# A change to a kernel

A Trainium2 kernel in raw Bass. Each change is traced through the code before it is run; then its result is given, and at the end why.

## The inputs

From the reference program:

~~~python
kernel_name = 'mk_decoder_preln_d1_seqx_r2_9893c3'
~~~

The reference program's inputs, by name, type and shape:

~~~text
x: float32 [8, 512, 512]
ctx_1024: float32 [8, 512, 512]
L0_attn_queries: float32 [4, 128, 512]
L0_attn_combiners: float32 [4, 512, 128]
L0_xattn_Wq: float32 [512, 512]
L0_xattn_bq: float32 [512]
L0_xattn_Wk: float32 [512, 512]
L0_xattn_bk: float32 [512]
L0_xattn_Wv: float32 [512, 512]
L0_xattn_bv: float32 [512]
L0_ffn_router_w: float32 [512, 16]
L0_ffn_router_b: float32 [16]
L0_ffn_w_gate: float32 [16, 512, 704]
L0_ffn_w_up: float32 [16, 512, 704]
L0_ffn_w_down: float32 [16, 704, 512]
L0_ffn_sw_gate: float32 [512, 704]
L0_ffn_sw_up: float32 [512, 704]
L0_ffn_sw_down: float32 [704, 512]
~~~

## The kernel

This version passes the check below. Parts that the changes do not touch are left out, as marked.

~~~python
from contextlib import ExitStack
import concourse.bass as bass
from concourse import mybir
F32 = mybir.dt.float32
F32R = mybir.dt.float32r
BF16 = mybir.dt.bfloat16
I32 = mybir.dt.int32
U32 = mybir.dt.uint32
U16 = mybir.dt.uint16
ALU = mybir.AluOpType
ACT = mybir.ActivationFunctionType
AX_X = mybir.AxisListType.X
P = 128
B, S, D = 8, 512, 512
NT = S // P
NC = D // P
H = NC
N = B * S
E, K, F = 16, 2, 704
# ... lines 20 to 31 left out
XS = 3
def three_pass(pe, out, parts, ready=None):
    last = None
    for c, (lh, ll, rh, rl) in enumerate(parts):
        if ready is not None:
            ready(c)
        for i, (left, right) in enumerate([(lh, rh), (lh, rl), (ll, rh)]):
            last = pe.matmul(out, left, right, start=(c == 0 and i == 0), stop=(c == len(parts) - 1 and i == 2))
    return last
def build(nc, a):
# ... lines 42 to 47 stand in the diff
        base, _ = nc.bump_sbuf(ROWS * D * 4)
        placed = []
        def at(row, shape, dt=F32):
            placed.append(row)
            return nc.alloc_sbuf_tensor_at(f"buffer{len(placed)}", [P] + shape, dt, offset=base + int(row * D * 4))
        shared = {
            "ident": sb("ident", [P, P], F32),
# ... lines 55 to 60 stand in the diff
        phase2(nc, ctx, a, Y, shared, at, attn)
# ... lines 62 to 68 stand in the diff
    def sem(name):
# ... lines 70 to 76 stand in the diff
            return range(NT) if b < B - 1 else [0, 1]
        return [LATE[name]] if name in LATE else []
    LAST_Q = (6, 7, 0, 1)
    def bank_of(step, b, i=0):
        return ps[LAST_Q[i] if (step, b) == ("Q", B - 1) else BANK[step][i]]
    s_mm = {k: ctx.enter_context(nc.semaphore(f"s_mm_{k}")) for k in BANK}
    s_ev = {k: ctx.enter_context(nc.semaphore(f"s_ev_{k}")) for k in BANK}
    def filled(eng, step, b, i=0):
        eng.wait_ge(s_mm[step], len(BANK[step]) * b + i + 1)
    def drained(eng, step, b, i=0):
        if 0 <= b < B:
            eng.wait_ge(s_ev[step], len(BANK[step]) * b + i + 1)
    WH, WL = at(22, [NC, D], F32R), at(26, [NC, D], F32R)
    VWH, VWL = at(30, [NC, D], F32R), at(34, [NC, D], F32R)
    QT = at(0, [H, H, P])
    CT = at(4, [H, H * P])
    key_row, bv_all = at(50, [D]), at(51, [D])
    rw = sb("rw", [P, NC, E], F32)
# ... lines 95 to 102 stand in the diff
    pairs = sb("pairs", [P, B, K, NT, 2], F32)
    slot_u = sb("slot_u", [P, B, K, NT], U32)
    magic, flip = sb("magic", [P, NT], I32), sb("flip", [P, NT], I32)
    eps_col = sb("eps_col", [P, 1], F32)
    table_probe = sb("table_probe", [P, 1], F32)
    x = [at(row, [NT, D]) for row in (46, 92, 18)]
    y = at(38, [NT, D])
    xT = at(8, [NC, S])
    mean_row, zeros = at(42, [S]), at(43, [D])
    G = at(12, [H * P])
    M = at(13, [H * P])
    y1h, y1l = at(68, [NC, S], F32R), at(72, [NC, S], F32R)
# ... lines 115 to 120 stand in the diff
    vh, vl = at(76, [NT, D], F32R), at(80, [NT, D], F32R)
    prob = at(88, [NT, S])
    halves_rows = [at(96, [2, D], U16), at(97, [2, D], U16)]
    halves_last = [at(row, [2, D], U16) for row in (38, 39, 48, 49)]
    def halves(b, t):
        return halves_last[t] if b == B - 1 else halves_rows[t % 2]
    TOKEN_PLACE = (0, 1, 0, 2, 1, 2, 1, 2)
    def token_rows(places, shape, dt=F32):
        parts = [at(row, shape, dt) for row in places]
# ... lines 130 to 142 left out
    mean = sb("mean", [P, NT], F32)
# ... lines 144 to 146 left out
    krow, smax, mr, nbias, rsum, rinv = (sb(n, [P, NT], F32) for n in ("krow", "smax", "mr", "nbias", "rsum", "rinv"))
    lg = sb("lg", [P, NT, E], F32)
    lmax, lsum, linv = (sb(n, [P, NT], F32) for n in ("lmax", "lsum", "linv"))
    top = sb("top", [P, NT, 8], F32)
    topi = sb("topi", [P, NT, 8], U32)
    eidx = sb("eidx", [P, NT, K], F32)
    oh = sb("oh", [P, K, NT, E], F32)
    picked = sb("picked", [P, NT, E], BF16)
    count = sb("count", [P, E], BF16)
# ... lines 156 to 167 stand in the diff
    s_qh, s_nb, s_ph = sem("s_qh"), sem("s_nb"), sem("s_ph")
    s_y2, s_base, s_xb = sem("s_y2"), sem("s_base"), sem("s_xb")
    s_stat = [sem(f"s_stat{k}") for k in range(3)]
    s_krow = sem("s_krow")
    s_lg, s_le, s_pick = sem("s_lg"), sem("s_le"), sem("s_pick")
    s_pair, s_empty, s_scat = sem("s_pair"), sem("s_empty"), sem("s_scat")
    s_fill = sem("s_fill")
    s_out, s_yout = sem("s_out"), [sem("s_yout0"), sem("s_yout1")]
    s_turn, s_ttop, s_tlow, s_th, s_tl = (sem(f"s_{k}") for k in ("turn", "ttop", "tlow", "th", "tl"))
    s_halves = sem("s_halves")
    s_zero, s_pad = sem("s_zero"), sem("s_pad")
    s_rw = sem("s_rw")
    s_dve = sem("s_dve")
    s_mean, s_mstored, s_mrow = sem("s_mean"), sem("s_mstored"), sem("s_mrow")
    s_xT, s_centred = sem("s_xT"), sem("s_centred")
    s_cnt = sem("s_cnt")
    def sync(sp):
        def load_x(b):
# ... lines 186 to 230 stand in the diff
            if name == "TURN":
                if b == 0:
                    sp.wait_ge(s_out, 16 * (B - 1))
                    for stored in s_yout:
                        sp.wait_ge(stored, 16 * NT * (B - 1) // 2)
# ... lines 236 to 238 left out
            if name == "STORE":
# ... lines 240 to 242 left out
                sp.dma_start(out[rows, :].rearrange("(t p) d -> p t d", p=P), x[b % XS][:]).then_inc(s_out, 16)
# ... lines 244 to 250 left out
    def gpsimd(pool):
        n_pool = [0]
        def link(ins):
            n_pool[0] += 1
            ins.then_inc(s_pool, 1)
            pool.wait_ge(s_pool, n_pool[0])
# ... lines 257 to 267 left out
        pool.iota(iota_e[:], [[1, E]], 0, 0, True).then_inc(s_const, 1)
# ... lines 269 to 271 left out
        def fill_tables():
            pool.wait_ge(s_zero, 1)
            for dst, dt in ((Y, U16), (out, F32)):
                row = zeros[:].bitcast(dt)
                pool.dma_start(dst[N:N + PAD, :].rearrange("(t p) d -> p t d", p=P),
                               row.unsqueeze(1).to_broadcast([P, PAD // P, row.shape[1]])).then_inc(s_pad, 16)
            pool.memset(slot_list[:, :, 1], 0.0).then_inc(s_empty, 1)
            pool.iota(slot_list[:, :, 0].bitcast(I32), [[0, E], [1, ET]], N, ET).then_inc(s_empty, 1)
            pool.wait_ge(s_empty, 2)
            pool.dma_start(slots.rearrange("(e p t) k -> p e (t k)", e=E, t=ET),
                           slot_list[:].rearrange("p (e t) k -> p e (t k)", e=E)).then_inc(s_fill, 16)
        def step(name, b):
# ... lines 284 to 296 stand in the diff
                                       ALU.subtract).then_inc(s_cl, 1)
            if name == "PV":
                if b == 0:
                    pool.wait_ge(s_pad, 32)
                if b < B - 2:
# ... lines 302 to 304 left out
                for t in range(NT):
                    pool.wait_ge(s_y2, NT * b + t + 1)
                    pool.tensor_tensor(x[b % XS][:, t, :], x[b % XS][:, t, :], y2[:, t, :],
                                       ALU.add).then_inc(s_base, 1)
# ... lines 309 to 311 left out
                for t in range(NT):
                    n = NT * b + t
                    if n >= 2:
                        pool.wait_ge(s_yout[t % 2], 16 * (n // 2))
                    words = y2[:, t, :].bitcast(U16).rearrange("p (d two) -> p d two", two=2)
                    for half in range(2):
                        last = pool.tensor_copy(halves(b, t)[:, half, :], words[:, :, 1 - half])
                    last.then_inc(s_halves, 1)
            if name == "LN1":
                for t in range(NT):
                    pool.wait_ge(s_y1, NT * b + t + 1)
                    pool.tensor_tensor(x[b % XS][:, t, :], x[b % XS][:, t, :], bv_all[:], ALU.add)\
                        .then_inc(s_xb, 1)
            if name == "SCATTER":
                pool.wait_ge(s_pair, 2 * (b + 1))
                if b == 0:
                    pool.wait_ge(s_fill, 16)
                for k in range(K):
                    for t in range(NT):
                        pool.indirect_dma_start(slots[:, :], bass.IndirectOffsetOnAxis(ap=slot_u[:, b, k, t:t + 1], axis=0),
                                                pairs[:, b, k, t, :], None, bounds_check=E * CAP - 1,
                                                oob_is_err=False).then_inc(s_scat, 16)
        return step
    def scalar(act):
        def copy(dst, src):
            return act.activation(dst, src, ACT.Copy)
# ... lines 338 to 347 left out
        def step(name, b):
# ... lines 349 to 353 left out
            if name == "T":
                for q in range(H):
                    filled(act, "T", b, q)
                    bank = bank_of("T", b, q)
                    copy(y[:, q, :], bank[:]).then_inc(s_ev["T"], 1)
            if name == "M":
                filled(act, "M", b)
                bank = bank_of("M", b, 0)
                copy(M[:], bank[:]).then_inc(s_ev["M"], 1)
            if name == "LN1":
                filled(act, "M", b)
# ... lines 365 to 373 stand in the diff
            if name == "INIT":
                for c in range(NC):
                    filled(act, "W", 0, c)
# ... lines 377 to 382 stand in the diff
                    copy(y1h[:, c, :], bank[:]).then_inc(s_y1h, 1)
            if name == "TOK":
                act.wait_ge(s_turn, 16 * NT * (b + 1))
                for t in range(NT):
                    copy(token_halves(b, t)[:, :, :, 1], turned(b, t)[:, 0:NC, :]).then_inc(s_ttop, 1)
                for t in range(NT):
# ... lines 389 to 391 left out
                    copy(th(b)[:, :, cols], tw(b)[:, :, cols]).then_inc(s_th, 1)
            if name == "LP":
                filled(act, "LP", b)
                bank = bank_of("LP", b)
                copy(logits_T[:], bank[0:2 * E, :]).then_inc(s_ev["LP"], 1)
            if name == "L1":
                act.wait_ge(s_lg, b + 1)
                for t in range(NT):
                    act.activation(lg[:, t, :], lg[:, t, :], ACT.Exp, bias=lmax[:, t:t + 1],
                                   accum_out=lsum[:, t:t + 1]).then_inc(s_le, 1)
                act.activation(table_probe[:], eps_col[:], ACT.Silu)
            if name == "Q":
# ... lines 404 to 410 stand in the diff
                bank = bank_of("G", b, 0)
                copy(G[:], bank[:]).then_inc(s_ev["G"], 1)
            if name == "SC":
                for t in range(NT):
                    act.wait_ge(s_nb, NT * b + t + 1)
                    filled(act, "SC", b, t)
                    bank = bank_of("SC", b, t)
                    act.activation(prob[:, t, :], bank[:], ACT.Exp, bias=nbias[:, t:t + 1],
                                         scale=SCALE, accum_out=rsum[:, t:t + 1]).then_inc(s_ev["SC"], 1)
            if name == "PT":
                for c in range(NT):
                    filled(act, "PT", b, c)
                    bank = bank_of("PT", b, c)
                    copy(ph[:, c, :], bank[:]).then_inc(s_ph, 1)
            if name == "C":
                act.wait_ge(s_c, 16 * (b + 1))
                if b >= 1:
                    filled(act, "SC", b - 1, NT - 1)
                for c in range(NC):
                    copy(ch[:, c, :], craw[:, c, :]).then_inc(s_ch, 1)
            for t in value_tiles(name, b):
                filled(act, "V", b, t)
                bank = bank_of("V", b, t)
                copy(vh[:, t, :], bank[:]).then_inc(s_vh, 1)
# ... lines 435 to 437 left out
    def vector(dve):
        n_dve = [0]
        def link(ins):
            n_dve[0] += 1
            ins.then_inc(s_dve, 1)
            dve.wait_ge(s_dve, n_dve[0])
# ... lines 444 to 452 left out
        def statistics(b, t):
            return dve.bn_stats(stats[:, t, :], x[b % XS][:, t, :])
        def deviations(k, b, used, counted=False):
# ... lines 456 to 461 left out
            link(last)
            if k == 0:
                dve.wait_ge(s_mstored, 16 * b)
                dve.tensor_copy(mean[:], mv[:, :, 0]).then_inc(s_mean, 1)
            dve.wait_ge(used, NT * b)
            inverse_deviation(k)
            dve.scalar_tensor_tensor(shift[k][:], mv[:, :, 0], -1.0, rstd[k][:], ALU.mult, ALU.mult)\
# ... lines 469 to 493 stand in the diff
                    dve.wait_ge(s_whi, c + 1)
                    filled(dve, "W", 0, c)
# ... lines 496 to 509 stand in the diff
                dve.wait_ge(s_turn, 16 * NT * (b + 1))
                for t in range(NT):
                    dve.tensor_copy(token_halves(b, t)[:, :, :, 0], turned(b, t)[:, NC:2 * NC, :]).then_inc(s_tlow, 1)
                for t in range(NT):
                    cols = slice(t * P, (t + 1) * P)
# ... lines 515 to 525 stand in the diff
                if b == 1:
                    key_row_ready(0)
                    for t in range(NT):
                        key_row_and_statistics(0, t)
                    key_row_bias()
                deviations(0, b, s_y0, counted=b >= 1)
            if name == "A":
                for t in range(NT):
                    filled(dve, "A", b, t)
                    bank = bank_of("A", b, t)
                    dve.scalar_tensor_tensor(x[b % XS][:, t, :], bank[:], rstd[0][:, t:t + 1], x[b % XS][:, t, :],
                                             ALU.mult, ALU.add).then_inc(s_ev["A"], 1)
# ... lines 538 to 543 stand in the diff
                dve.tensor_tensor(vl[:, t, :], bank[:], vh[:, t, :].bitcast(F32), ALU.subtract)\
                    .then_inc(s_ev["V"], 1)
            if name == "V":
                if b == B - 1:
                    for t in value_tiles(name, b):
# ... lines 549 to 560 left out
            if name == "Y1T":
                for c in range(NC):
                    dve.wait_ge(s_y1h, NC * b + c + 1)
                    filled(dve, "Y1T", b, c)
                    bank = bank_of("Y1T", b, c)
                    dve.tensor_tensor(y1l[:, c, :], bank[:], y1h[:, c, :].bitcast(F32), ALU.subtract)\
                        .then_inc(s_ev["Y1T"], 1)
            if name == "Q":
                for c in range(NC):
# ... lines 570 to 576 stand in the diff
                dve.wait_ge(s_krow, b + 1)
                for t in range(NT):
                    filled(dve, "SC", b, t)
                    bank = bank_of("SC", b, t)
                    link(dve.reduce_max(smax[:, t:t + 1], bank[:], AX_X))
                    link(dve.tensor_tensor(mr[:, t:t + 1], smax[:, t:t + 1], krow[:, t:t + 1], ALU.add))
                    dve.tensor_scalar(nbias[:, t:t + 1], mr[:, t:t + 1], krow[:, t:t + 1], -SCALE,
                                      ALU.subtract, ALU.mult).then_inc(s_nb, 1)
            if name == "PT":
                for c in range(NT):
# ... lines 587 to 589 left out
                    dve.tensor_tensor(pl[:, c, :], bank[:], ph[:, c, :].bitcast(F32), ALU.subtract)\
                        .then_inc(s_ev["PT"], 1)
            if name == "PV":
                drained(dve, "SC", b, NT - 1)
                link(dve.reciprocal(rinv[:], rsum[:]))
                for t in range(NT):
# ... lines 596 to 598 left out
                    dve.scalar_tensor_tensor(x[b % XS][:, t, :], bank[:], rinv[:, t:t + 1],
                                                   x[b % XS][:, t, :], ALU.mult, ALU.add).then_inc(s_ev["PV"], 1)
# ... lines 601 to 603 left out
            if name == "L1":
# ... lines 605 to 607 left out
                dve.tensor_tensor(lg[:], bank[:, :, E:2 * E], lg[:], ALU.add).then_inc(s_ev["LX"], 1)
                drained(dve, "LX", b)
                dve.tensor_reduce(lmax[:], lg[:], AX_X, ALU.max, negate=True).then_inc(s_lg, 1)
            if name == "L2":
# ... lines 612 to 625 left out
                dve.tensor_tensor(picked[:], oh[:, 0], oh[:, 1], ALU.add).then_inc(s_pick, 1)
# ... lines 627 to 632 left out
            if name == "X":
# ... lines 634 to 638 left out
                last.then_inc(s_ev["X"], 1)
                drained(dve, "X", b)
# ... lines 641 to 655 left out
    def tensor(pe):
        def f32_group(out, pairs):
            for i, (left, right) in enumerate(pairs):
                last = pe.matmul(out, left, right, start=(i == 0), stop=(i == len(pairs) - 1))
            return last
        def transposes(step, b, src, c):
# ... lines 662 to 664 left out
            last.then_inc(s_mm[step], 1)
        pe.wait_ge(s_const, 8)
        def scores(b, t):
            cols = slice(t * P, (t + 1) * P)
            ready = (lambda c: drained(pe, "Q", b, c)) if (b, t) == (B - 1, 0) else None
            three_pass(pe, bank_of("SC", b, t)[:], [(qh[:, c, cols], ql[:, c, cols], ch[:, c, :], cl[:, c, :])
                                                    for c in range(NC)], ready).then_inc(s_mm["SC"], 1)
        def step(name, b):
            if name == "INIT":
                for j in range(NC):
                    pe.wait_ge(s_wqk[j], 32)
                    for c in range(NC):
                        last = pe.matmul(bank_of("W", b, c)[:], wq_raw[:, j, c * P:(c + 1) * P], wk_raw[:, j, :],
# ... lines 678 to 694 stand in the diff
                pe.wait_ge(s_cl, NC * (b + 1))
                drained(pe, "PV", b - 1, 3)
                drained(pe, "A", b, 2)
            if name in LATE:
                drained(pe, "Q", b, LATE[name] - 2)
            if name == "V" or name in LATE:
                for t in value_tiles(name, b):
                    cols = slice(t * P, (t + 1) * P)
                    parts = [(ch[:, c, cols], cl[:, c, cols], VWH[:, c, :], VWL[:, c, :]) for c in range(NC)]
# ... lines 704 to 717 stand in the diff
                for c in range(NC):
                    if b < B - 1:
# ... lines 720 to 726 stand in the diff
                drained(pe, "LP", b - 1)
                pe.wait_ge(s_rw, 2)
                products = [(rwp[:, c, :], y[:, c, :]) for c in range(NC) for y in (th(b), tl(b))]
                f32_group(bank_of("LP", b)[0:2 * E, :], products).then_inc(s_mm["LP"], 1)
            if name == "LX":
                drained(pe, "LP", b)
                drained(pe, "X", b - 1)
                for t in range(NT):
                    last = pe.transpose(bank_of("LX", b)[:, t * 2 * E:(t + 1) * 2 * E], logits_T[:, t * P:(t + 1) * P],
                                        ident[0:2 * E, 0:2 * E])
                last.then_inc(s_mm["LX"], 1)
            if name == "G":
                pe.wait_ge(s_y0, NT * (b + 1))
                for q in range(H):
                    cols = slice(q * P, (q + 1) * P)
                    last = f32_group(bank_of("G", b)[:, cols], [(y[:, t, cols], y[:, t, cols]) for t in range(NT)])
                last.then_inc(s_mm["G"], 1)
                if b >= 1:
                    drained(pe, "Q", b - 1, NC - 1)
# ... lines 746 to 753 stand in the diff
                for q in range(H):
                    pe.matmul(bank_of("T", b, q)[:], G[:, q * P:(q + 1) * P], CT[:, q, :],
                              start=True, stop=True).then_inc(s_mm["T"], 1)
            if name == "SC":
# ... lines 758 to 761 left out
            if name == "X":
                pe.wait_ge(s_pick, b + 1)
                drained(pe, "LX", b)
                pe.wait_ge(s_cnt, b)
                for t in range(NT):
                    pairs = [(before[:], picked[:, t, :])] + [(ones[:], picked[:, i, :]) for i in range(t)]
# ... lines 768 to 773 stand in the diff
                    last = f32_group(bank_of("M", b)[:, cols], [(QT[:, h, q, :], y[:, q, cols]) for q in range(H)])
                last.then_inc(s_mm["M"], 1)
            if name == "PT":
                drained(pe, "SC", b, NT - 1)
                drained(pe, "T", b + 1, 3)
                for c in range(NT):
                    transposes("PT", b, prob, c)
            if name == "A":
                drained(pe, "M", b)
                pe.wait_ge(s_centred, NC * (b + 1))
                drained(pe, "SC", b - 1, 3)
                for t in range(NT):
                    if t == NT - 1:
                        drained(pe, "PT", b - 1, 0)
# ... lines 788 to 791 left out
                    last.then_inc(s_mm["A"], 1)
            if name == "PV":
                def probabilities_and_values(c):
                    drained(pe, "PT", b, c)
# ... lines 796 to 798 left out
                else:
                    drained(pe, "PT", b, NT - 1)
                    drained(pe, "V", b, NT - 2)
                for t in range(NT):
                    cols = slice(t * P, (t + 1) * P)
                    ready = probabilities_and_values if (b, t) == (B - 1, 0) else None
                    three_pass(pe, bank_of("PV", b, t)[:], [(ph[:, c, cols], pl[:, c, cols], vh[:, c, :], vl[:, c, :])
                                                            for c in range(NT)], ready).then_inc(s_mm["PV"], 1)
        return step
    return {"sync": sync, "gpsimd": gpsimd, "scalar": scalar, "vector": vector, "tensor": tensor,
            "filled": filled, "drained": drained, "s_cl": s_cl, "s_krow": s_krow, "s_xb": s_xb, "s_base": s_base,
            "s_yout": s_yout, "s_out": s_out, "s_scat": s_scat, "s_turn": s_turn, "s_ttop": s_ttop, "s_tlow": s_tlow,
            "s_tl": s_tl, "th": th, "tl": tl}
def phase2(nc, ctx, a, Y, shared, at, attn):
    out = a["out"]
    slot_list, slots = shared["slot_list"], shared["slots"]
    filled, drained = attn["filled"], attn["drained"]
# ... lines 816 to 819 left out
    def sem(name):
        return ctx.enter_context(nc.semaphore(name))
# ... lines 822 to 838 left out
    s_raw = [sem(f"t_raw{i}") for i in range(RAW)]
    s_wh, s_wl = sem("t_wh"), sem("t_wl")
    s_xg, s_xp, s_xtop, s_xlow = sem("t_xg"), sem("t_xp"), sem("t_xtop"), sem("t_xlow")
    s_xh, s_xl = sem("t_xh"), sem("t_xl")
    s_gu, s_silu, s_ht, s_hh, s_hl = sem("t_gu"), sem("t_silu"), sem("t_ht"), sem("t_hh"), sem("t_hl")
    s_down, s_ost = sem("t_down"), sem("t_ost")
    s_list = sem("t_list")
    s_add = [sem(f"t_add{i}") for i in range(ET)]
# ... lines 847 to 856 left out
    n_chunks = (1 + E) * WC
    FIRST = RING - RAW
    ahead = {"V": [("WEIGHTS", (0, 2))], "Q": [("WEIGHTS", (2, 6)), ("TURN", 0)], "SC": [("WEIGHTS", (6, 8))],
             "V3": [("TOK", 0), ("WEIGHTS", (8, FIRST)), ("TURN", 1)]}
# ... lines 861 to 881 stand in the diff
            if (name, b) == ("A", B - 1):
                order.append(("RAW", 0))
    router = {(0, 1): [("LP", 0)], (0, 2): [("LX", 0), ("L1", 0), ("L2", 0)], (0, 3): [("TOK", 1)], (0, 5): [("X", 0)],
              (1, 0): [("LP", 1), ("TOK", 2)], (1, 1): [("LX", 1), ("L1", 1), ("L2", 1)], (1, 2): [("LP", 2), ("X", 1)],
              (1, 3): [("LX", 2), ("L1", 2), ("L2", 2)], (1, 5): [("X", 2)]}
    scatter_after = {(0, 5): 0, (1, 3): 1, (1, 5): 2}
    for b in range(3, B):
        router.setdefault((b - 1, 0), []).append(("TOK", b))
# ... lines 890 to 893 left out
    def ring_slot_free(eng, n):
        if n < 4:
            filled(eng, "A", B - 1, NT - 1)
        elif n < 6:
            eng.wait_ge(attn["s_cl"], NC * B)
# ... lines 899 to 911 left out
        job, _, _, last = groups[g]
# ... lines 913 to 932 left out
        after = tiles_of[g + 1] if g + 1 < NG and groups[g + 1][0] > 0 else 0
# ... lines 934 to 943 left out
    def sync(sp):
# ... lines 945 to 961 left out
        def load_weights(n):
# ... lines 963 to 967 left out
            sp.dma_start(wraw[n % RAW][:], a["wts"][job, :, i * D:(i + 1) * D]).then_inc(s_raw[n % RAW], 16)
# ... lines 969 to 988 left out
        sp.dma_start(slot_list[:].rearrange("p (e t) k -> p e (t k)", e=E),
                     slots.rearrange("(e p t) k -> p e (t k)", e=E, t=ET)).then_inc(s_list, 16)
# ... lines 991 to 997 left out
    def gpsimd(pool):
        step = attn["gpsimd"](pool)
        def split(n):
            pool.wait_ge(s_wh, n + 1)
            pool.tensor_tensor(wl[n % RING][:], wraw[n % RAW][:], wh[n % RING][:].bitcast(F32),
                               ALU.subtract).then_inc(s_wl, 1)
# ... lines 1004 to 1019 left out
        for g, (job, part, tiles, last) in enumerate(groups):
# ... lines 1021 to 1032 left out
            for t in range(tiles):
                pool.wait_ge(s_ost, tiles_before[g] + t + 1)
                if job == 0:
                    pool.wait_ge(attn["s_out"], 16 * (part + 1))
                    pool.dma_start(out[part * S + t * P:part * S + (t + 1) * P, :], ost[:, t, :],
                                   accum_op=ALU.add).then_inc(s_add[t], 16)
# ... lines 1039 to 1042 left out
                pool.indirect_dma_start(out[:, :], rows_at(part, t), ost[:, t, :], None,
                                        bounds_check=N + PAD - 1, compute_op=ALU.add).then_inc(s_add[t], 16)
# ... lines 1045 to 1048 left out
    def scalar(act):
        step = attn["scalar"](act)
        def copy(dst, src):
            return act.activation(dst, src, ACT.Copy)
        def split(n):
# ... lines 1054 to 1058 left out
            copy(wh[n % RING][:], wraw[n % RAW][:]).then_inc(s_wh, 1)
        def x_top(g, t):
            copy(halves_of(t)[:, :, :, 1], xp[t][:, 0:NC, :]).then_inc(s_xtop, 1)
        def x_hi(g, t):
# ... lines 1063 to 1066 left out
            copy(xh[:, :, cols], xw[:, :, cols]).then_inc(s_xh, 1)
        def h_hi(u):
            g, c, j = units[u]
            first, n = cuts(g)[j]
            act.wait_ge(s_ht, u + 1)
            copy(hh[0:rows_of(c), c, first:first + n], product_of(u)[0:rows_of(c), 0:n]).then_inc(s_hh, 1)
# ... lines 1073 to 1112 left out
    def vector(dve):
# ... lines 1114 to 1122 left out
        def h_lo(u):
            g, c, j = units[u]
            first, n = cuts(g)[j]
# ... lines 1126 to 1128 left out
            dve.tensor_tensor(lo[:, first:first + n], product_of(u)[0:rows, 0:n],
                              hh[0:rows, c, first:first + n].bitcast(F32), ALU.subtract).then_inc(s_hl, 1)
# ... lines 1131 to 1133 left out
        for g, (job, part, _, _) in enumerate(groups):
            for c in range(FC):
                for j, (first, n) in enumerate(cuts(g)):
# ... lines 1137 to 1142 left out
                    dve.tensor_tensor(product_of(u)[0:rows_of(c), 0:n], up_bank[u % 2][rows, 0:n],
                                      silu[u % TMP][0:rows_of(c), 0:n], ALU.mult).then_inc(s_ht, 1)
# ... lines 1145 to 1150 left out
            for what, gx, t in tail(g):
# ... lines 1152 to 1168 left out
                else:
# ... lines 1170 to 1172 left out
                    dve.tensor_scalar(ost[:, t, :], down_bank[n % 2][:], gate, None, ALU.mult).then_inc(s_ost, 1)
# ... lines 1174 to 1230 left out
def kernel(x, ctx_1024, L0_attn_queries, L0_attn_combiners, L0_xattn_Wq, L0_xattn_bq, L0_xattn_Wk, L0_xattn_bk,
# ... lines 1232 to 1247 left out
    c = np.asarray(L0_attn_combiners).reshape(H, H, P, P)
    gate, up, down, sgate, sup, sdown = (np.asarray(w) for w in (
        L0_ffn_w_gate, L0_ffn_w_up, L0_ffn_w_down, L0_ffn_sw_gate, L0_ffn_sw_up, L0_ffn_sw_down))
    arrays = {
        "x": np.asarray(x),
        "xT": np.ascontiguousarray(np.asarray(x).transpose(0, 2, 1)),
        "ctxT": np.ascontiguousarray(np.asarray(ctx_1024).transpose(0, 2, 1)),
        "QT": np.ascontiguousarray(q.transpose(3, 0, 2, 1)),
# ... lines 1256 to 1262 stand in the diff
    }
    nc = bacc.Bacc("TRN2", target_bir_lowering=False, num_devices=1)
    args = {k: nc.dram_tensor(f"in_{k}", v.shape, F32, kind="ExternalInput").ap() for k, v in arrays.items()}
    args["out"] = nc.dram_tensor("out_tokens", (N + PAD, D), F32, kind="ExternalOutput").ap()
    build(nc, args)
    r = run_bass_kernel_spmd(nc, [{f"in_{k}": v for k, v in arrays.items()}], core_ids=[0])
    return r.results[0]["out_tokens"][:N].reshape(B, S, D)
~~~

## The check

Each version is built for the chip and then run in the instruction-level simulator with its race detector on. The run must end, and the outputs must be finite and agree with the reference within bounds. A version can fail by a data race, a semaphore race, a deadlock, NaN or inf, wrong values, a read of memory that it has not written, or a refusal by the build. The simulator fills memory that was never written with NaN and refuses most reads of bytes that still belong to an earlier tile.

## Change 1, to the kernel above

~~~diff
--- before.py
+++ after.py
@@ -42,6 +42,7 @@
     Y = nc.dram_tensor("tokens_normed", (N + PAD, 2 * D), U16, kind="Internal").ap()
     slots = nc.dram_tensor("slots", (E * CAP, 2), F32, kind="Internal").ap()
     means = nc.dram_tensor("means", (B, S), F32, kind="Internal").ap()
+    key_column = nc.dram_tensor("key_row", (D,), F32, kind="Internal").ap()
     with ExitStack() as ctx:
         def sb(name, shape, dt):
             return ctx.enter_context(nc.sbuf_tensor(name, shape, dt))
@@ -55,6 +56,7 @@
             "slot_list": sb("slot_list", [P, NSLOT, 2], F32),
             "slots": slots,
             "means": means,
+            "key_column": key_column,
             "ps": [ctx.enter_context(nc.psum_tensor(f"ps{i}", [P, 512], F32)) for i in range(BANKS)],
         }
         attn = phase1(nc, ctx, a, Y, shared, at)
@@ -62,7 +64,7 @@
 def phase1(nc, ctx, a, Y, shared, at):
     out = a["out"]
     ident, slot_list, slots = shared["ident"], shared["slot_list"], shared["slots"]
-    means = shared["means"]
+    means, key_column = shared["means"], shared["key_column"]
     ps = shared["ps"]
     def sb(name, shape, dt):
         return ctx.enter_context(nc.sbuf_tensor(name, shape, dt))
@@ -70,7 +72,7 @@
         return ctx.enter_context(nc.semaphore(name))
     BANK = {"Y1T": (0, 1, 2, 3), "V": (4, 5, 6, 7), "Q": (4, 5, 6, 7), "G": (1,),
             "T": (6, 7, 0, 1), "SC": (2, 3, 4, 5), "M": (7,), "PT": (0, 1, 2, 3), "A": (5, 6, 7, 0), "PV": (1, 2, 3, 4),
-            "W": (5, 6, 7, 0), "KR": (4,), "QB": (2,), "LP": (6,), "LX": (7,), "X": (7,)}
+            "W": (5, 6, 7, 0), "LP": (6,), "LX": (7,), "X": (7,)}
     LATE = {"V2": 2, "V3": 3}
     def value_tiles(name, b):
         if name == "V":
@@ -95,8 +97,8 @@
     rwp = sb("rwp", [P, NC, 2 * E], F32R)
     logits_T = sb("logits_T", [2 * E, S], F32)
     rb_all = sb("rb_all", [P, E], F32)
-    bias_col = sb("bias_col", [P, 2 * NC], F32)
-    qbias = sb("qbias", [P, 2 * NC + 1], F32)
+    qbias = sb("qbias", [P, NC + 1], F32)
+    key_sums = sb("key_sums", [P, NC], F32)
     before = sb("before", [P, P], BF16)
     ones = sb("ones", [P, P], BF16)
     iota_e = sb("iota_e", [P, E], F32)
@@ -115,6 +117,8 @@
     qh, ql = at(52, [NC, S], F32R), at(56, [NC, S], F32R)
     wk_raw = at(52, [NC, D])
     wq_raw, wv_raw = at(88, [NC, D]), at(84, [NC, D])
+    wq_rows, wk_rows = at(68, [NC, D]), at(72, [NC, D])
+    bk_row, bq_row = at(96, [D]), at(97, [D])
     krow_products = at(56, [NT, D])
     craw = at(14, [NC, S])
     ch, cl = at(60, [NC, S], F32R), at(64, [NC, S], F32R)
@@ -156,12 +160,14 @@
     pos2 = sb("pos2", [P, K, NT, E], F32)
     pos = sb("pos", [P, K, NT], F32)
     slot = sb("slot", [P, K, NT], F32)
-    s_w, s_small = sem("s_w"), sem("s_small")
+    s_CT, s_QT, s_small = sem("s_CT"), sem("s_QT"), sem("s_small")
     s_wqk, s_wv = [sem(f"s_wqk{j}") for j in range(NC)], sem("s_wv")
     s_x = [sem(f"s_x{i}") for i in range(XS)]
     s_c = sem("s_c")
     s_const, s_pool = sem("s_const"), sem("s_pool")
-    s_bkb, s_init, s_wh, s_whi = sem("s_bkb"), sem("s_init"), sem("s_wh"), sem("s_whi")
+    s_wh, s_whi = sem("s_wh"), sem("s_whi")
+    s_wq_rows, s_wk_rows, s_biased, s_summed = (sem(f"s_{k}") for k in ("wq_rows", "wk_rows", "biased", "summed"))
+    s_key_stored, s_key_row = sem("s_key_stored"), sem("s_key_row")
     s_y0, s_y1, s_y1h = sem("s_y0"), sem("s_y1"), sem("s_y1h")
     s_ch, s_cl = sem("s_ch"), sem("s_cl")
     s_vh = sem("s_vh")
@@ -186,45 +192,50 @@
             if b >= XS:
                 sp.wait_ge(s_out, 16 * (b - XS + 1))
             sp.dma_start(x[b % XS][:], a["x"][b].rearrange("(t p) d -> p t d", p=P)).then_inc(s_x[b % XS], 16)
-        def small_loads():
-            for dst, src in ((bias_col[:, 0:NC], a["bq"].rearrange("(c p) -> p c", p=P)),
-                             (bias_col[:, NC:2 * NC], a["bk"].rearrange("(c p) -> p c", p=P)),
-                             (bv_all[:], a["bv"].partition_broadcast(P)),
-                             (rb_all[:], a["rb"].partition_broadcast(P)),
-                             (rw[:], a["rw"].rearrange("(c p) e -> p c e", p=P))):
-                with nc.allow_non_contiguous_dma(reason="a few columns of biases"):
-                    sp.dma_start(dst, src).then_inc(s_small, 16)
+        def load_transposed(b):
+            sp.dma_start(xT[:], a["xT"][b].rearrange("(c p) n -> p c n", p=P)).then_inc(s_xT, 16)
+        def load_context(b):
+            sp.dma_start(craw[:], a["ctxT"][b].rearrange("(c p) k -> p c k", p=P)).then_inc(s_c, 16)
         for j in range(NC):
             rows = slice(j * P, (j + 1) * P)
             sp.dma_start(wq_raw[:, j, :], a["WqT"][rows, :]).then_inc(s_wqk[j], 16)
             sp.dma_start(wk_raw[:, j, :], a["WkT"][rows, :]).then_inc(s_wqk[j], 16)
             if j == 1:
                 load_x(0)
-        small_loads()
         sp.dma_start(wv_raw[:], a["Wv"].rearrange("(c p) n -> p c n", p=P)).then_inc(s_wv, 16)
-        sp.dma_start(CT[:], a["CT"]).then_inc(s_w, 16)
-        sp.dma_start(QT[:], a["QT"]).then_inc(s_w, 16)
-        def load_transposed(b):
-            sp.dma_start(xT[:], a["xT"][b].rearrange("(c p) n -> p c n", p=P)).then_inc(s_xT, 16)
-        load_transposed(0)
-        def load_context(b):
-            sp.dma_start(craw[:], a["ctxT"][b].rearrange("(c p) k -> p c k", p=P)).then_inc(s_c, 16)
-        load_context(0)
+        sp.dma_start(CT[:], a["CT"]).then_inc(s_CT, 16)
+        def first_loads():
+            load_context(0)
+            sp.dma_start(wq_rows[:], a["Wq"].rearrange("(p c) d -> p c d", c=NC)).then_inc(s_wq_rows, 16)
+            sp.dma_start(bk_row[:], a["bk"].partition_broadcast(P)).then_inc(s_wq_rows, 16)
+            sp.dma_start(wk_rows[:], a["Wk"].rearrange("(c p) d -> p c d", p=P)).then_inc(s_wk_rows, 16)
+            sp.dma_start(bq_row[:], a["bq"].partition_broadcast(P)).then_inc(s_wk_rows, 16)
+            load_x(1)
+            for dst, src in ((bv_all[:], a["bv"].partition_broadcast(P)), (rb_all[:], a["rb"].partition_broadcast(P)),
+                             (rw[:], a["rw"].rearrange("(c p) e -> p c e", p=P))):
+                sp.dma_start(dst, src).then_inc(s_small, 16)
+            load_x(2)
         def step(name, b):
             if name == "C" and b >= 1:
                 sp.wait_ge(s_cl, NC * b)
                 load_context(b)
             if name == "MEAN":
                 sp.wait_ge(s_mean, b + 1)
-                with nc.allow_non_contiguous_dma(reason="one number per partition and tile"):
-                    sp.dma_start(means[b].rearrange("(t p) -> p t", p=P), mean[:]).then_inc(s_mstored, 16)
+                sp.dma_start(means[b].rearrange("(p t) -> p t", t=NT), mean[:]).then_inc(s_mstored, 16)
+                if b == 0:
+                    load_transposed(0)
+                    sp.dma_start(QT[:], a["QT"]).then_inc(s_QT, 16)
                 sp.wait_ge(s_mstored, 16 * (b + 1))
                 if b >= 1:
                     sp.wait_ge(s_centred, NC * b)
                 sp.dma_start(mean_row[:], means[b].partition_broadcast(P)).then_inc(s_mrow, 16)
                 if b == 0:
-                    for first in range(1, XS):
-                        load_x(first)
+                    first_loads()
+            if name == "KEY":
+                sp.wait_ge(s_summed, NC)
+                sp.dma_start(key_column.rearrange("(p c) -> p c", c=NC), key_sums[:]).then_inc(s_key_stored, 16)
+                sp.wait_ge(s_key_stored, 16)
+                sp.dma_start(key_row[:], key_column.partition_broadcast(P)).then_inc(s_key_row, 16)
             if name == "A" and b + 1 < B:
                 filled(sp, "A", b, NT - 1)
                 load_transposed(b + 1)
@@ -284,13 +295,19 @@
             if name == "MEAN":
                 pool.wait_ge(s_xT, 16 * (b + 1))
                 pool.wait_ge(s_mrow, 16 * (b + 1))
-                for c in range(NC):
-                    pool.tensor_tensor(xT[:, c, :], xT[:, c, :], mean_row[:], ALU.subtract).then_inc(s_centred, 1)
-                if b == 0:
-                    fill_tables()
-            if name == "C":
-                if b >= 1:
-                    filled(pool, "SC", b - 1, NT - 1)
+                by_tile = mean_row[:].rearrange("q (p t) -> q t p", t=NT)
+                for c in range(NC):
+                    tokens = xT[:, c, :].rearrange("q (t p) -> q t p", t=NT)
+                    pool.tensor_tensor(tokens, tokens, by_tile, ALU.subtract).then_inc(s_centred, 1)
+            if name == "KEY":
+                for weights, bias, loaded in ((wq_rows, bk_row, s_wq_rows), (wk_rows, bq_row, s_wk_rows)):
+                    pool.wait_ge(loaded, 32)
+                    for c in range(NC):
+                        pool.tensor_tensor(weights[:, c, :], weights[:, c, :], bias[:], ALU.mult).then_inc(s_biased, 1)
+                pool.tensor_tensor(bq_row[:], bq_row[:], bk_row[:], ALU.mult).then_inc(s_biased, 1)
+                fill_tables()
+            if name == "C" and b >= 1:
+                filled(pool, "SC", b - 1, NT - 1)
                 for c in range(NC):
                     pool.wait_ge(s_ch, NC * b + c + 1)
                     pool.tensor_tensor(cl[:, c, :], craw[:, c, :], ch[:, c, :].bitcast(F32),
@@ -365,9 +382,19 @@
                 normalise(1, y, b, s_y1)
             if name == "Y2" and b == B - 1:
                 normalise_x2(b)
+            if name == "RW":
+                act.wait_ge(s_small, 16 * 3)
+                copy(rwp[:, :, 0:E], rw[:]).then_inc(s_rw, 1)
+            if name == "KEY":
+                def row_sum(column, products, n):
+                    act.wait_ge(s_biased, n)
+                    act.activation(products, products, ACT.Copy, accum_out=column).then_inc(s_summed, 1)
+                for c in range(NC):
+                    row_sum(key_sums[:, c:c + 1], wq_rows[:, c, :], c + 1)
+                for c in range(NC):
+                    row_sum(qbias[:, c:c + 1], wk_rows[:, c, :], NC + c + 1)
+                row_sum(qbias[:, NC:NC + 1], bq_row[:], 2 * NC + 1)
             if name == "WV":
-                act.wait_ge(s_small, 16 * 5)
-                copy(rwp[:, :, 0:E], rw[:]).then_inc(s_rw, 1)
                 act.wait_ge(s_wv, 16)
                 for c in range(NC):
                     copy(VWH[:, c, :], wv_raw[:, c, :]).then_inc(s_wh, 1)
@@ -377,6 +404,8 @@
                     bank = bank_of("W", b, c)
                     copy(WH[:, c, :], bank[:]).then_inc(s_whi, 1)
             if name == "Y1T":
+                if b == 0:
+                    act.wait_ge(s_summed, 2 * NC + 1)
                 for c in range(NC):
                     filled(act, "Y1T", b, c)
                     bank = bank_of("Y1T", b, c)
@@ -404,7 +433,7 @@
                 for c in range(NC):
                     filled(act, "Q", b, c)
                     bank = bank_of("Q", b, c)
-                    act.activation(qh[:, c, :], bank[:], ACT.Identity, bias=qbias[:, 2 * c:2 * c + 1])\
+                    act.activation(qh[:, c, :], bank[:], ACT.Identity, bias=qbias[:, c:c + 1])\
                        .then_inc(s_qh, 1)
             if name == "G":
                 filled(act, "G", b)
@@ -469,25 +498,24 @@
                 .then_inc(s_stat[k], 1)
         def key_row_ready(b):
             dve.wait_ge(s_y1, NT * (b + 1))
-            if b >= 1:
+            if b == 0:
+                dve.wait_ge(s_key_row, 16)
+                dve.wait_ge(s_summed, 2 * NC + 1)
+            else:
                 filled(dve, "PT", b - 1, NT - 1)
         def key_row_and_statistics(b, t):
             last = dve.tensor_tensor_reduce(krow_products[:, t, :], y[:, t, :], key_row[:], 1.0, 0.0,
                                             ALU.mult, ALU.add, krow[:, t:t + 1])
-            if b + 1 < B:
+            if 0 < b < B - 1:
                 if t == 0:
                     dve.wait_ge(s_x[(b + 1) % XS], 16 * ((b + 1) // XS + 1))
                 last = statistics(b + 1, t)
             if t == NT - 1:
                 link(last)
         def key_row_bias():
-            dve.tensor_tensor(krow[:], krow[:], qbias[:, 2 * NC:2 * NC + 1].to_broadcast([P, NT]), ALU.add)\
+            dve.tensor_tensor(krow[:], krow[:], qbias[:, NC:NC + 1].to_broadcast([P, NT]), ALU.add)\
                 .then_inc(s_krow, 1)
         dve.wait_ge(s_const, 8)
-        dve.wait_ge(s_small, 16 * 5)
-        for c in range(NC):
-            last = dve.tensor_copy(M[:, c * P:(c + 1) * P], bias_col[:, NC + c:NC + c + 1].to_broadcast([P, P]))
-        last.then_inc(s_bkb, 1)
         def step(name, b):
             if name == "INIT":
                 for c in range(NC):
@@ -496,14 +524,17 @@
                     bank = bank_of("W", b, c)
                     dve.tensor_tensor(WL[:, c, :], bank[:], WH[:, c, :].bitcast(F32), ALU.subtract)\
                         .then_inc(s_ev["W"], 1)
-                filled(dve, "KR", 0)
-                bank = bank_of("KR", b, 0)
-                dve.tensor_copy(key_row[:], bank[:]).then_inc(s_ev["KR"], 1)
             if name == "WV":
                 for c in range(NC):
                     dve.wait_ge(s_wh, c + 1)
                     last = dve.tensor_tensor(VWL[:, c, :], wv_raw[:, c, :], VWH[:, c, :].bitcast(F32), ALU.subtract)
                 last.then_inc(s_wh, 1)
+            if name == "C" and b == 0:
+                for c in range(NC):
+                    dve.wait_ge(s_ch, c + 1)
+                    dve.tensor_tensor(cl[:, c, :], craw[:, c, :], ch[:, c, :].bitcast(F32), ALU.subtract)\
+                        .then_inc(s_cl, 1)
+            if name == "RW":
                 dve.wait_ge(s_rw, 1)
                 dve.tensor_tensor(rwp[:, :, E:2 * E], rw[:], rwp[:, :, 0:E].bitcast(F32), ALU.subtract).then_inc(s_rw, 1)
             if name == "TOK":
@@ -515,11 +546,6 @@
                     dve.wait_ge(s_th, NT * b + t + 1)
                     dve.tensor_tensor(tl(b)[:, :, cols], tw(b)[:, :, cols], th(b)[:, :, cols].bitcast(F32),
                                       ALU.subtract).then_inc(s_tl, 1)
-            if name == "QB":
-                filled(dve, "QB", 0)
-                bank = bank_of("QB", b, 0)
-                dve.tensor_copy(qbias[:], bank[:, 0:2 * NC + 1]).then_inc(s_ev["QB"], 1)
-                drained(dve, "QB", 0)
             if name == "ST0":
                 if b == 0:
                     dve.wait_ge(s_x[0], 16)
@@ -538,6 +564,11 @@
             if name == "LN1":
                 drained(dve, "A", b, NT - 1)
                 deviations(1, b, s_y1)
+                if b == 0:
+                    dve.wait_ge(s_x[1], 16)
+                    for t in range(NT):
+                        last = statistics(1, t)
+                    link(last)
             def residual(t):
                 dve.wait_ge(s_vh, NT * b + t + 1)
                 bank = bank_of("V", b, t)
@@ -570,7 +601,7 @@
                     dve.wait_ge(s_qh, NC * b + c + 1)
                     filled(dve, "Q", b, c)
                     bank = bank_of("Q", b, c)
-                    dve.scalar_tensor_tensor(ql[:, c, :], bank[:], qbias[:, 2 * c:2 * c + 1],
+                    dve.scalar_tensor_tensor(ql[:, c, :], bank[:], qbias[:, c:c + 1],
                                                qh[:, c, :].bitcast(F32), ALU.add, ALU.subtract)\
                         .then_inc(s_ev["Q"], 1)
             if name == "SC":
@@ -678,17 +709,6 @@
                                          start=(j == 0), stop=(j == NC - 1))
                         if j == NC - 1:
                             last.then_inc(s_mm["W"], 1)
-                pe.wait_ge(s_bkb, 1)
-                pe.wait_ge(s_small, 16 * 5)
-                f32_group(bank_of("KR", b)[:], [(M[:, j * P:(j + 1) * P], wq_raw[:, j, :])
-                                                for j in range(NC)]).then_inc(s_mm["KR"], 1)
-            if name == "QB":
-                bank = bank_of("QB", b)
-                for c in range(NC):
-                    f32_group(bank[:, 2 * c:2 * c + 2],
-                              [(wk_raw[:, j, c * P:(c + 1) * P], bias_col[:, j:j + 2]) for j in range(NC)])
-                f32_group(bank[:, 2 * NC:2 * NC + 1], [(M[:, j * P:(j + 1) * P], bias_col[:, j:j + 1])
-                                                       for j in range(NC)]).then_inc(s_mm["QB"], 1)
             if name == "V":
                 if b == 0:
                     pe.wait_ge(s_wh, NC + 1)
@@ -704,14 +724,12 @@
                     three_pass(pe, bank_of("V", b, t)[:], parts).then_inc(s_mm["V"], 1)
             if name == "Y1T":
                 pe.wait_ge(s_y1, NT * (b + 1))
-                if b == 0:
-                    drained(pe, "QB", 0)
                 for c in range(NC):
                     if c > 0:
                         drained(pe, "PV", b - 1, c - 1)
                     transposes("Y1T", b, y, c)
             if name == "Q":
-                if b < B - 1:
+                if 0 < b < B - 1:
                     drained(pe, "Y1T", b, NC - 1)
                 if b == 0:
                     drained(pe, "W", 0, NC - 1)
@@ -720,7 +738,7 @@
                         drained(pe, "V", b, c)
                     cols = slice(c * P, (c + 1) * P)
                     parts = [(WH[:, j, cols], WL[:, j, cols], y1h[:, j, :], y1l[:, j, :]) for j in range(NC)]
-                    ready = (lambda j: drained(pe, "Y1T", b, j)) if (b, c) == (B - 1, 0) else None
+                    ready = (lambda j: drained(pe, "Y1T", b, j)) if b in (0, B - 1) and c == 0 else None
                     three_pass(pe, bank_of("Q", b, c)[:], parts, ready).then_inc(s_mm["Q"], 1)
             if name == "LP":
                 pe.wait_ge(s_tl, NT * (b + 1))
@@ -746,8 +764,7 @@
                     scores(b - 1, 0)
             if name == "T":
                 if b == 0:
-                    pe.wait_ge(s_w, 32)
-                    drained(pe, "KR", 0)
+                    pe.wait_ge(s_CT, 16)
                     drained(pe, "W", 0, NC - 1)
                 drained(pe, "Q", b - 1, 3)
                 drained(pe, "G", b)
@@ -768,6 +785,8 @@
                     last = f32_group(bank_of("X", b)[:, t * E:(t + 1) * E], pairs + [(ones[:], count[:])])
                 last.then_inc(s_mm["X"], 1)
             if name == "M":
+                if b == 0:
+                    pe.wait_ge(s_QT, 16)
                 drained(pe, "T", b, H - 1)
                 for h in range(H):
                     cols = slice(h * P, (h + 1) * P)
@@ -861,21 +880,24 @@
     order = []
     for i in range(-1, B):
         steps = [("Y1T", i), ("V", i), ("ST0", i + 1), ("LN0", i + 1), ("MEAN", i + 1), ("STORE", i - 1),
-                 ("INIT", i + 1), ("Q", i), ("G", i + 1), ("QB", i + 1), ("T", i + 1), ("WV", i + 1), ("SC", i), ("M", i + 1), ("PT", i),
+                 ("INIT", i + 1), ("Q", i), ("G", i + 1), ("T", i + 1), ("SC", i), ("M", i + 1), ("PT", i),
                  ("C", i + 1), ("A", i + 1), ("LN1", i + 1), ("PV", i), ("LN2", i)]
         if i == B - 1:
             steps = [("Y1T", i), ("STORE", i - 1), ("V", i), ("Q", i), ("SC", i), ("V2", i), ("PT", i), ("V3", i), ("PV", i),
                      ("LN2", i), ("STORE", i)]
         if i == -1:
+            steps = [("WV", 0)] + steps
+            steps.remove(("ST0", 0))
             steps.remove(("C", 0))
-            steps.insert(steps.index(("WV", 0)), ("C", 0))
-            steps.remove(("MEAN", 0))
-            steps.insert(steps.index(("WV", 0)), ("MEAN", 0))
+            steps = [("ST0", 0)] + steps
+            steps.insert(steps.index(("M", 0)), ("C", 0))
+            steps.insert(steps.index(("A", 0)), ("KEY", 0))
             steps.append(("V", 0))
         if i == 0:
             steps.remove(("V", 0))
+            steps.append(("RW", 0))
         for name, b in steps:
-            if 0 <= b < (1 if name in ("INIT", "WV", "QB") else B):
+            if 0 <= b < (1 if name == "INIT" else B):
                 order.append((name, b))
             if i == B - 1:
                 order += ahead.get(name, [])
@@ -1256,7 +1278,7 @@
         "CT": np.ascontiguousarray(c.transpose(2, 1, 0, 3)).reshape(P, H, H * P),
         "WqT": np.ascontiguousarray(np.asarray(L0_xattn_Wq).T),
         "WkT": np.ascontiguousarray(np.asarray(L0_xattn_Wk).T),
-        "Wv": np.asarray(L0_xattn_Wv),
+        "Wq": np.asarray(L0_xattn_Wq), "Wk": np.asarray(L0_xattn_Wk), "Wv": np.asarray(L0_xattn_Wv),
         "bq": np.asarray(L0_xattn_bq), "bk": np.asarray(L0_xattn_bk), "bv": np.asarray(L0_xattn_bv),
         "rw": np.asarray(L0_ffn_router_w), "rb": np.asarray(L0_ffn_router_b),
         "wts": np.concatenate([chunks(sgate[None], sup[None], sdown[None]), chunks(gate, up, down)], 0),
~~~

### Trace

1. The diff, in order.
- DRAM `key_column` is added and passed through `shared`.
- `BANK` loses "KR" (bank 4) and "QB" (bank 2).
- `bias_col` goes, `qbias` shrinks to NC+1 columns, and `key_sums` is added.
- `wq_rows` takes rows 68–71, `wk_rows` 72–75, `bk_row` 96 and `bq_row` 97.
- `s_w` splits into `s_CT` and `s_QT`; `s_bkb` and `s_init` go; six semaphores arrive.
- Sync: loads are reordered, `s_small` now counts three DMAs, the `means` layout changes, and a KEY step is added.
- Pool: centring uses a permuted view, KEY is added, and C for b=0 leaves.
- Scalar: RW and KEY are added, WV loses its `s_small` wait, and Y1T gains an `s_summed` wait.
- Vector: the prologue `s_small` wait and the M fill go; C 0, RW and `statistics(1, t)` are added; `qbias` columns are renumbered.
- Tensor: KR and QB go, Q 0 uses `ready`, and T and M wait on the split semaphores.
- `order` changes, and so do the inputs.

2. Order. For i=-1 the list becomes ST0, WV, LN0, MEAN, INIT, G, T, C, M, KEY, A, LN1, V, all at b=0. For i=0 it is Y1T 0, ST0 1, LN0 1, MEAN 1, Q 0 and onward, with RW 0 last. `steps.remove` meets an existing entry each time. `LP` needs `s_rw` at 2. Its entries sit in the `router` table keyed by later groups, so RW precedes it.

3. Does the new layout of `means` give the right token? `mean[p,t]` goes to address p*4+t. `by_tile` "q (p t) -> q t p" returns element p*4+t at [t,p], and `tokens` puts token t*128+p at the same place. The values agree.

4. Key row. `wq_rows[p,c,:]` is Wq row 4p+c, multiplied by bk and summed into `key_sums[p,c]`. It is stored at 4p+c, so `key_row[d]` is Wq[d,:]·bk, which is what KR formed from WqT. `wk_rows[p,c,:]` is Wk row c*128+p times bq, landing in `qbias[:, c]`, and column 4 is bq·bk on every partition. Both Q readers use column c and the bias uses NC, so the numbers hold.

5. Semaphores of KEY. `s_wq_rows` and `s_wk_rows` each receive two DMAs and are waited on at 32, the full total. `s_biased` runs 1–4, 5–8, 9 on Pool alone, and ACT waits n=1..9. `s_summed` rises to 9 on ACT alone; Sync waits 4, Vector 9. `s_key_stored` is waited on before the reload, and `s_key_row` before `key_row` is read. No wait can be met by a mixture of increments.

6. Overlay of rows 68–75 and 96–97. ACT overwrites `y1h` in Y1T 0 after `act.wait_ge(s_summed, 2 * NC + 1)`, which covers Pool's products too. Vector writes `y1l` only after `s_y1h`. Rows 96–97 are next written as `halves` in PV 0, far behind Y1T 0. This closes.

7. PSUM. Bank 4 is first written by V 0 and bank 2 by Y1T 0 or later, with nothing earlier there now that KR and QB are gone. W on 5, 6, 7, 0 is drained before T by `drained(pe, "W", 0, NC - 1)`. G on bank 1 is drained before T's fourth output. Q 0, c=0 waits `drained(pe, "Y1T", 0, j)` for j=0..3, and c=1..3 follow on the same queue. That closes as well.

8. Statistics. `statistics(1, t)` in LN1 0 waits `s_x[1]` at 16 and follows the linked work of `deviations(1, 0, ...)`. ST0 1 then uses `counted=True`. `key_row_and_statistics` skips b=0, so nothing is counted twice. QT is waited on in M 0 and CT in T 0.

9. Removed waits on `s_small`. The old code had `dve.wait_ge(s_small, 16 * 5)` in the Vector prologue, `act.wait_ge(s_small, 16 * 5)` in WV and `pe.wait_ge(s_small, 16 * 5)` in INIT. All three are gone. The only replacement is `act.wait_ge(s_small, 16 * 3)` in RW, at the end of i=0. Three loads count on it: `bv_all`, `rb_all`, `rw`. Who reads each first?
`rw` is read in RW after the wait. `rb_all` belongs to the router, whose path passes `s_rw`. `bv_all` is read by Pool in LN1:
`pool.wait_ge(s_y1, NT * b + t + 1)` and then `pool.tensor_tensor(x[b % XS][:, t, :], x[b % XS][:, t, :], bv_all[:], ALU.add)`.

10. Is that read at b=0, t=0 ordered behind the `bv_all` DMA through some chain? Pool waits `s_y1` at 1, from ACT's `normalise` in LN1 0. Formerly any Vector-derived statistic carried the prologue's `s_small` wait, and so did ACT from WV. Now ACT before LN1 0 has waited on `s_wv`, `s_c`, `s_biased`, PSUM fills and statistics. Vector has waited on `s_const`, `s_x[0]`, `s_wh`, `s_whi`, `s_ch` and A. Tensor has waited on `s_wqk`, `s_CT`, `s_QT`, `s_centred` and so forth. Pool itself has waited on `s_xT`, `s_mrow`, `s_wq_rows`, `s_wk_rows` and `s_zero`. None of these is `s_small`, and Sync never waits on it.

11. Could an unseen line hold such a wait? A former wait for the complete count would read 16 * 5, and with only 48 increments remaining it would have to appear as changed in the diff. No other changed line waits on `s_small`.

12. Could queue order stand in? `load_x(1)` and the weight rows are issued before `bv_all` on the same queue. The Trainium skill's DMA page says that completion is not FIFO per issuing engine, and that only the full semaphore count shows that data has landed. In any case the waits Pool meets belong to DMAs issued before `bv_all`, so they say nothing of it. `key_row`, issued later, is waited on only in ST0 1, and by Vector.

13. Forecast. The reordering, layouts and overlays hold. The certain fault is Pool's LN1 0 read of `bv_all`, with no ordering against the DMA writing it. This holds on every schedule, even where the bytes happen to have landed, so the race detector should report it. The race is the first finding expected.

Verdict before the run: it fails with a data race (chance of passing: 5 in 100).

### Result

The version failed with a data race.

~~~text
RaceCondition: Single-core race (core 0)
READ(buffer8_56) without proper synchronization with prior op WRITE(buffer8_56) that updates s_small to 16, but this READ only waited on s_small >= 0. The prior op is SDMA packets on HWDGE queue of SP (qSPDynamicHW) engines 0,1,2,3,4,5,6,7,8,9,10,11,12,13,14,15 (#21 on engine 0).
Prior Instruction I-206 :  SP DMACopy out=[dt.float32@buffer8_56_set:[[512, 128], [1, 512]]] in=[dt.float32@in_bv_set:[[0, 128], [1, 512]]] queue=qSPDynamicHW mode=Copy oob_is_err=True cce_op=AluOpType.bypass single_packet=False ant_dge_precooked=True  update:S[s_small]+=16
Current Instruction I-1179 :  PL TensorTensor wait:S[s_y1]>=1 out=[dt.float32@buffer9_57_set:[[2048, 128], [1, 512]]] in=[dt.float32@buffer9_57_set:[[2048, 128], [1, 512]], dt.float32@buffer8_56_set:[[512, 128], [1, 512]]] op=AluOpType.add  update:S[s_xb]++1
~~~

## Trying a fix

Steps 9 and 10 found this fault. `buffer8_56` is `bv_all`, I-206 is its load, which takes `s_small` to 16, and I-1179 is Pool's LN1 add, waiting only for `s_y1` at 1. Pool needs the full 48 first.

~~~diff
--- before.py
+++ after.py
@@ -336,4 +336,6 @@
                     last.then_inc(s_halves, 1)
             if name == "LN1":
+                if b == 0:
+                    pool.wait_ge(s_small, 16 * 3)
                 for t in range(NT):
                     pool.wait_ge(s_y1, NT * b + t + 1)
~~~

The three loads give 48 increments in all, so a wait for 48 proves that `bv_all` has landed before Pool's first read, and later batches follow on Pool. Sync issues the loads in MEAN 0, before anything that needs Pool's LN1, so no cycle arises. `rw` is already guarded through RW, and `rb_all` likely too. The remaining risk is a second fault in the reordered steps or the left-out lines. Chance of passing: 85 in 100.

The patched version passed the check.

The patched version passed, so Pool's first `bv_all` read now follows its load in the checked run; the patched version was not run on a chip. This cures the fault. Because the three loads share `s_small`, the wait for 48 also holds Pool's first LN1 add until `rb_all` and `rw` have landed. The try's "`rb_all` likely too" rested on a left-out reader. The printed lines show no second place to mend.

## Why change 1 failed

A buffer that a DMA fills needs its first reader on each engine ordered behind that load's completion, here by a chain of waits from the load's semaphore; a wait on work that is not itself ordered behind the load gives none. Before the change, Vector's prologue, Scalar's WV and Tensor's INIT each waited for `16 * 5`, so `s_y1` rose behind all the small loads and Pool inherited that order.

On a chip, a late load would put bytes that are not yet `bv` into the sum; how often was not run.

The trace in hindsight. The forecast was right, and steps 9 and 10 decided it. In step 12, "the waits Pool meets belong to DMAs issued before `bv_all`" holds for the printed DMA waits, `s_xT`, `s_mrow`, `s_wq_rows` and `s_wk_rows`; the line that raises `s_zero` is not printed.

Step 11 excludes too little: a left-out wait for 48 or less would not have had to change in the diff. The failing run settled that doubt for Pool's read. Steps 2 and 9 leaned on left-out lines for the router's insertion and the `rb_all` read, and step 10 for the body of `normalise`. The patched version's pass agrees with the conclusions of steps 3 to 8.

To carry over. When a change deletes or postpones waits on a semaphore that one or more loads raise, list every buffer those loads fill and trace its first reader on each engine, including readers that were ordered only through another engine's wait.
